# A change to a kernel

A Trainium2 kernel in raw Bass. Each change is traced through the code before it is run; then its result is given, and at the end why.

## The inputs

The reference program's inputs, by name, type and shape:

~~~text
x: float32 [4096, 256]
adj: int32 [4096, 4096]
L0_gnn_W_self: float32 [256, 256]
L0_gnn_b_self: float32 [256]
L0_gnn_W_nb: float32 [256, 256]
L0_gnn_b_nb: float32 [256]
L0_gnn_W_comb: float32 [512, 256]
L0_gnn_b_comb: float32 [256]
L0_ffn_Wg: float32 [256, 8]
L0_ffn_bg: float32 [8]
L0_ffn_W1: float32 [8, 256, 256]
L0_ffn_b1: float32 [8, 256]
L0_ffn_W2: float32 [8, 256, 256]
L0_ffn_b2: float32 [8, 256]
~~~

## The kernel

This version passes the check below. Parts that the changes do not touch are left out, as marked.

~~~python
from contextlib import ExitStack
import concourse.bass as bass
from concourse import mybir
ALU = mybir.AluOpType
ACT = mybir.ActivationFunctionType
AX = mybir.AxisListType
F32 = mybir.dt.float32
F16 = mybir.dt.float16
F8 = mybir.dt.float8e4
I32 = mybir.dt.int32
U32 = mybir.dt.uint32
RED = bass.bass_isa.ReduceOp
P = 128
Q = 32
G = P // Q
EPS = 1e-5
XS = 2.0 ** 11
def gnn_moe_kernel(nc, x, adj, W_self, b_self, W_nb, b_nb, W_comb, b_comb, Wg, bg, W1, b1, W2, b2, out):
    N, D = x.shape
    E, _, H = W1.shape
    NT = N // P
    B = 4
    NG = NT // B
    KT = D // P
    NQ = N // G
    TT = 2 * P
    CAP = N + TT
    ET = -(-((2 * N + E * (TT - 1)) // TT) // B) * B
    DUM = ET - 2 * N // TT
    RW = 2 * D + 2
    assert D == H == 2 * P and N % (G * P) == 0 and E == 8 and B == 4
    xs_dram = nc.dram_tensor("dispatched", (E * CAP + DUM * TT, RW), F16, kind="Internal").ap()
    yp_dram = nc.dram_tensor("pair_out", (2 * N + (E + DUM) * TT, D), F32, kind="Internal").ap()
    x_v = x.rearrange("(g k c e) d -> g k c (e d)", g=G, k=NG, c=Q, e=B)
    out_v = out.rearrange("(g k c e) d -> g k c (e d)", g=G, k=NG, c=Q, e=B)
    adj_v = adj.rearrange("(b k r e) (g j) -> k e g r b j", b=G, k=NG, r=Q, e=B, g=G)
    yp_v = yp_dram[0:2 * N, :].rearrange("(g k c e) d -> g k c (e d)", g=G, k=NG, c=Q, e=2 * B)
    with ExitStack() as ctx:
        def sb(name, shape, dt):
            return ctx.enter_context(nc.sbuf_tensor(name, shape, dt))
        def sem(name):
            return ctx.enter_context(nc.semaphore(name))
        bank = [ctx.enter_context(nc.psum_tensor(f"bank{i}", [P, 512], F32)) for i in range(8)]
# ... lines 44 to 52 left out
        rows = sb("rows", [P, NT * RW], F16)
        row16 = rows[:, :].rearrange("p (t d) -> p t d", t=NT)
        self_sb = rows[:, :].bitcast(F32).rearrange("p (t d) -> p t d", t=NT)
        z_flat = sb("z_flat", [P, NT * (D + 1)], F16)
        z_hi = z_flat[:, :].rearrange("p (t d) -> p t d", t=NT)
        z_lo = sb("z_lo", [P, NT, D], F16)
        stage = sb("stage", [P, 4, 2, NQ], I32)
        mask = sb("mask", [P, 2, G, NQ], F8)
        maskT = sb("maskT", [P, 4, G * NQ], F8)
        w12 = sb("w12", [P, E, 2, 2, KT, H], F16)
        wst = sb("wst", [P, 2, KT, H], F32)
        b1c = sb("b1c", [P, E, KT], F32)
# ... lines 65 to 75 left out
        iota8 = sb("iota8", [P, E], F32)
        region = sb("region", [P, E], F32)
        mhalf = sb("mhalf", [P, B], F32)
        pid = sb("pid", [P, NT, 2], I32)
        st6 = sb("st6", [P, 2, B, 6], F32)
        mv = sb("mv", [P, B, 2], F32)
        ve = sb("ve", [P, 2, NT], F32)
# ... lines 83 to 93 left out
        tidf = sb("tidf", [P, B, 2], F32)
        hot = sb("hot", [P, 2, B, E], F32)
        both = sb("both", [P, B, E], F16)
        base = sb("base", [P, B + 1, E], F16)
# ... lines 98 to 101 left out
        slot = sb("slot", [P, NT, 2], I32)
# ... lines 103 to 118 left out
        s12 = sb("s12", [P, 2], F32)
# ... lines 120 to 127 left out
        texp = sb("texp", [P, ET], F32)
        tjmp = sb("tjmp", [P, ET], F32)
        padf = sb("padf", [P, E], F32)
        tab = sb("tab", [P, 2, ET], I32)
        padrow = sb("padrow", [P, E], I32)
        enum = sb("enum", [P, 4, 2], I32)
        pad = sb("pad", [P, 2, 2 * D], F16)
        padn = sb("padn", [P, E + DUM, 2], I32)
        mask16 = mask[:, :, :, :].rearrange("p a b c -> p (a b c)").bitcast(F16)
        wf = mask16[:, 0:4 * KT * D].rearrange("p (q t n) -> p q t n", q=2, t=KT)
        hl = mask16[:, 4 * KT * D:4 * KT * D + 8 * D].rearrange("p (a n) -> p a n", a=4)
        b2_bc = z_flat[:, :].bitcast(F32)[:, 0:E * H].rearrange("p (e n) -> p e n", e=E)
        ring = stage[:, :, :, :].rearrange("p a b c -> p (a b c)").bitcast(F32)
        cuts = [0]
        def cut(n):
            cuts[0] += n
            assert cuts[0] <= 8 * NQ
            return ring[:, cuts[0] - n:cuts[0]]
# ... lines 146 to 149 left out
        cuts[0] = 0
        R = 4
        erow = cut(R * RW).bitcast(F16).rearrange("p (a s n) -> p a s n", a=R, s=2)
        ehid = cut(2 * TT * KT).rearrange("p (a t n) -> p a t n", a=2, t=KT)
        ehl = cut(2 * TT * KT).bitcast(F16).rearrange("p (a q t n) -> p a q t n", a=2, q=2, t=KT)
        exT = cut(2 * TT * KT).bitcast(F16).rearrange("p (a q n) -> p a (q n)", a=2, q=4)
        tio = cut(ET * E).rearrange("p (t e) -> p t e", t=ET)
# ... lines 157 to 160 left out
        ysb = self_sb[:, 0:2 * R, 0:D].rearrange("p (a s) n -> p a s n", s=2)
# ... lines 162 to 167 left out
        s_w, s_small, s_b12 = sem("weights_loaded"), sem("small_loaded"), sem("expert_biases_loaded")
        s_x = [sem("x0_loaded"), sem("x1_loaded"), sem("x2_loaded"), sem("x_rest_loaded")]
        s_iot, s_b2 = sem("table_iotas"), sem("b2_loaded")
        s_io, s_cst, s_idt, s_pad = sem("iotas"), sem("constants"), sem("identity"), sem("pad_rows")
# ... lines 172 to 181 left out
        s_xh2, s_hi2, s_lo2, s_tp2, s_xT2, s_lgp = (sem(n) for n in (
            "normalised2", "hi2", "lo2", "transposed2", "transposed2_copied", "logits_product"))
        s_lg = sem("logits")
        s_rc, s_both, s_sl, s_rkp, s_slot = (sem(n) for n in ("route_chain", "one_hots", "slot_chain", "ranks", "slots"))
        s_id, s_sc = sem("pair_numbers"), [sem("first_dispatched"), sem("second_dispatched")]
        s_ew, s_emx, s_emr, s_ech, s_es, s_et, s_eh, s_el = (sem(n) for n in (
            "expert_weights_loaded", "expert_max", "expert_max_all", "expert_chain", "expert_scales", "expert_scaled",
            "expert_hi", "expert_lo"))
        s_tot, s_tch, s_tab, s_padw, s_dum = (sem(n) for n in (
            "totals", "table_chain", "tables", "pads_written", "dummies_written"))
        s_wd, s_wx, s_wc, s_wm = sem("logit_gap"), sem("gap_exp"), sem("mix_chain"), sem("mix_weights")
        s_er = [sem(f"expert_rows_loaded{i}") for i in range(R)]
        s_etp, s_idc, s_exT, s_ehp, s_eg, s_ehi, s_elo, s_eyp, s_ey = (sem(n) for n in (
            "e_transposed", "e_numbers_copied", "e_transposed_copied", "e_hidden_product", "e_hidden", "e_hidden_hi", "e_hidden_lo",
            "e_out_product", "e_out"))
        s_ysc = [sem(f"outputs_scattered{i}") for i in range(R)]
        s_yl, s_o1, s_o2, s_out = [sem("pairs_loaded0"), sem("pairs_loaded1")], sem("first_added"), sem("second_added"), sem("out_written")
        class Chain:
            def __init__(self, eng, s, base):
                self.eng, self.s, self.base, self.n = eng, s, base, 0
            def __call__(self, ins):
                self.n += 1
                ins.then_inc(self.s, 1)
                self.eng.wait_ge(self.s, self.base + self.n)
        def flat(a, t):
            return a[:, at(t), :].rearrange("p o n -> p (o n)")
        def spread(a, n=B):
            return a[:, :].rearrange("p (o e) -> p o e", o=1).to_broadcast((P, n, E))
        def at(t, n=1):
            return slice(t, t + n) if isinstance(t, int) else bass.ds(t, n)
        def div(t, u, known, lag, n):
            return (known - lag) // n if known is not None else (B // n) * kreg[0] + (u - lag) // n
        kreg = [None]
        X1, NORM, LOGIT, SCORE, HOT, SLOT = 3, 4, 6, 9, 12, 15
        EMAX, ESCALE, ESPLIT = 4, 5, 6
        GATE_STEPS = NT + SLOT - B + 1
        def steps(eng, step, peel, end, total=None, tail=0):
            total = NT if total is None else total
            for t in range(B * peel):
                step(t, t, t)
            with eng.Fori(peel, total // B - tail) as k:
                kreg[0] = k
                for e in range(B):
                    step(B * k + e, e, None)
            for t in range(total - B * tail, end):
                step(t, t, t)
        def live(known, lag, total=None):
            total = NT if total is None else total
            return known is None or 0 <= known - lag < total
        def write_pads(eng, to, n, s):
            to = to.rearrange("(p s) n -> p s n", s=2)
            eng.dma_start(to[:, :, 0:2 * D], pad[:, :, :]).then_inc(s, 16)
            eng.dma_start(to[:, :, 2 * D:RW].bitcast(I32).rearrange("p s o -> p (s o)"), padn[:, n, :],
                          allow_slow_non_contiguous=True).then_inc(s, 16)
        def load_experts(eng, held, lags, t, u, known):
            kept = {j: r for j, r in held.get("tiles", {}).items() if u > 0}
            held["tiles"] = {}
            for lag in lags:
                if live(known, lag, ET):
                    held[lag] = kept.get(u - lag)
                    if held[lag] is None:
                        held[lag] = eng.value_load(tab[0:1, 1, at(t - lag)], min_val=0, max_val=E - 1)
                    kept[u - lag] = held[lag]
            held["tiles"] = {j: r for j, r in kept.items() if j > u - max(lags)}
        def apart(eng):
            eng.nop(nofuse=True)
        block = ctx.enter_context(nc.Block())
        @block.sync
        def _(sp):
            def load_x(k, s):
                for g in range(G):
                    sp.dma_start(x_sb[Q * g:Q * g + Q, B * k:B * k + B, :].rearrange("p e d -> p (e d)"),
                                 x_v[g, k]).then_inc(s, 16)
            load_x(0, s_x[0])
            for w, m in enumerate((W_self, W_nb)):
                sp.dma_start(wraw[:, w], m.rearrange("(t p) n -> p t n", p=P)).then_inc(s_w, 16)
            sp.dma_start(wraw[:, 2:4].rearrange("p w t n -> p (w t) n"),
                         W_comb.rearrange("(t p) n -> p t n", p=P)).then_inc(s_w, 16)
            for k in range(1, NG):
                load_x(k, s_x[min(k, 3)])
            def load_adj(t, u, known):
                for h in range(2):
                    s = 2 * (u % 2) + h
                    if known is None or known >= 2:
                        sp.wait_ge((s_mD, s_mA)[h], t - 1)
                    for g in range(G):
                        if known is not None:
                            src = adj_v[t // B, t % B, g]
                        else:
                            src = adj_v[bass.ds(kreg[0], 1), u, g].rearrange("o r b j -> (o r) b j")
                        sp.dma_start(stage[Q * g:Q * g + Q, s], src[:, 2 * h:2 * h + 2, :]).then_inc(s_adj[s], 16)
            sp.wait_ge(s_cp, 1)
            sp.wait_ge(s_wf, 2)
            steps(sp, load_adj, 1, NT)
            sp.wait_ge(s_pad, 2)
            sp.wait_ge(s_tab, 2)
            for e in range(E):
                row = sp.value_load(padrow[0:1, e:e + 1], min_val=0, max_val=E * CAP - TT)
                write_pads(sp, xs_dram[bass.ds(row, TT), :], e, s_padw)
            sp.wait_ge(s_padw, 32 * E)
            sp.wait_ge(s_dum, 32 * DUM)
            for c in range(2):
                sp.wait_ge(s_sc[c], 16 * NT)
            def load_rows(t, u, known):
                a = u % R
                if known is None or known >= R:
                    sp.wait_ge(s_etp, t - R + 1)
                    sp.wait_ge(s_idc, t - R + 1)
                    apart(sp)
                row = sp.value_load(tab[0:1, 0, at(t)], min_val=0, max_val=E * CAP + (DUM - 1) * TT)
                sp.dma_start(erow[:, a], xs_dram[bass.ds(row, TT), :].rearrange("(p s) n -> p s n", s=2)).then_inc(s_er[a], 16)
            steps(sp, load_rows, 1, ET, ET)
            for a in range(R):
                sp.wait_ge(s_ysc[a], 32 * (ET // R))
            def load_pairs(k, par, first):
                if not first:
                    sp.wait_ge(s_o2, B * (k - 1))
                    apart(sp)
                for g in range(G):
                    src = yp_v[g, k] if first else yp_v[g, at(k)].rearrange("o c n -> (o c) n")
                    sp.dma_start(yin[Q * g:Q * g + Q, par].rearrange("p e k n -> p (e k n)"), src).then_inc(s_yl[par], 16)
            for k in range(2):
                load_pairs(k, k, True)
            with sp.Fori(1, NG // 2) as kk:
                for par in range(2):
                    load_pairs(2 * kk + par, par, False)
            sp.wait_ge(s_out, 16 * G * NG)
        @block.gpsimd
        def _(pool):
# ... lines 311 to 316 left out
            gp.iota(diff[:, :], [[1, P]], base=0, channel_multiplier=-1).then_inc(s_io, 1)
            gp.memset(mhalf[:, :], -0.5).then_inc(s_io, 1)
            small = dict(channel_multiplier=0, allow_small_or_imprecise_dtypes=True)
            gp.iota(iota8[:, :], [[1, E]], base=0, **small).then_inc(s_io, 1)
            gp.iota(region[:, :], [[CAP, E]], base=0, **small).then_inc(s_io, 1)
            for g in range(G):
                pool.wait_ge(s_io, 4 + g)
                gp.iota(pid[Q * g:Q * g + Q, :, :], [[2 * P, NG], [2, B], [1, 2]], base=2 * NQ * g,
                        channel_multiplier=2 * B).then_inc(s_io, 1)
            pool.wait_ge(s_io, 8)
            gp.memset(pad[:, :, :], 0.0).then_inc(s_pad, 1)
            gp.iota(padn[:, :, :], [[TT, E + DUM], [1, 2]], base=2 * N, channel_multiplier=2).then_inc(s_pad, 1)
            def rstd(k):
                pool.wait_ge(s_ve, k + 1)
                gp.tensor_tensor(rs[:, 0, B * k:B * k + B], ve[:, 0, B * k:B * k + B], mhalf[:, :], ALU.pow).then_inc(s_rs, 1)
            rstd(0)
            pool.wait_ge(s_fmx, 2)
            gp.partition_all_reduce(fmr[:, :], fmx[:, :], P, RED.absmax).then_inc(s_fmr, 1)
            for k in range(1, NG):
                rstd(k)
            for e in range(E):
                pool.dma_start(b1c[:, e, :], b1[e].rearrange("(t p) -> p t", p=P), allow_slow_non_contiguous=True).then_inc(s_b12, 16)
            pool.wait_ge(s_pad, 2)
            for q in range(DUM):
                write_pads(pool, xs_dram[E * CAP + q * TT:E * CAP + (q + 1) * TT, :], E + q, s_dum)
            def expert_load(k):
                if k:
                    pool.wait_ge(s_el, 2 * k)
                for w, m in enumerate((W1, W2)):
                    pool.dma_start(wst[:, w], m[k].rearrange("(t p) n -> p t n", p=P)).then_inc(s_ew, 16)
            def expert_max(k):
                pool.wait_ge(s_emx, k + 1)
                gp.partition_all_reduce(emr[:, :], emx[:, :], P, RED.absmax).then_inc(s_emr, 1)
            def expert_scale(k):
                pool.wait_ge(s_es, k + 1)
                for w in range(2):
                    gp.tensor_scalar(wst[:, w], wst[:, w], s12[:, w:w + 1], None, ALU.mult).then_inc(s_et, 1)
            def expert_split(k):
                pool.wait_ge(s_et, 2 * k + 2)
                for w in range(2):
                    gp.tensor_copy(w12[:, k, w, 0], wst[:, w]).then_inc(s_eh, 1)
                pool.wait_ge(s_eh, 2 * k + 2)
                for w in range(2):
                    gp.tensor_tensor(w12[:, k, w, 1], wst[:, w], w12[:, k, w, 0], ALU.subtract).then_inc(s_el, 1)
            def numbers(k, c):
                gp.tensor_copy(self_sb[:, B * k:B * k + B, D:D + 1].bitcast(I32), pid[:, B * k:B * k + B, c:c + 1]).then_inc(s_id, 1)
            def dispatch(k, c):
                if c == 0:
                    pool.wait_ge(s_lo2, B * k + B)
                    pool.wait_ge(s_hi2, B * k + B)
                    pool.wait_ge(s_slot, k + 1)
                else:
                    pool.wait_ge(s_sc[0], 16 * B * (k + 1))
                numbers(k, c)
                pool.wait_ge(s_id, 2 * k + c + 1)
                for t in range(B * k, B * k + B):
                    gp.indirect_dma_start(
                        out=xs_dram[:, :], out_offset=bass.IndirectOffsetOnAxis(ap=slot[:, t, c:c + 1], axis=0),
                        in_=self_sb[:, t, :].bitcast(F16), in_offset=None).then_inc(s_sc[c], 16)
            expert_load(0)
            for s in range(GATE_STEPS + 1):
                if 0 <= s - X1 < NT:
                    t = s - X1
                    pool.wait_ge(s_ve2, t + 1)
                    gp.tensor_tensor(rs[:, 1, t:t + 1], ve[:, 1, t:t + 1], mhalf[:, 0:1], ALU.pow).then_inc(s_rs2, 1)
                for lag, part in ((EMAX, expert_max), (ESCALE, expert_scale), (ESPLIT, expert_split)):
                    if 0 <= s - lag < NT and (s - lag) % B == 0:
                        part((s - lag) // B)
                        if part is expert_split and s - lag + B < NT:
                            expert_load((s - lag) // B + 1)
                if s == NT + X1:
                    pool.wait_ge(s_mm, NT)
                    gp.iota(q256[:, :, :], [[0, E], [TT, N // TT]], base=0, **small).then_inc(s_iot, 1)
                    gp.iota(tio[:, :, :], [[1, ET], [0, E]], base=0, **small).then_inc(s_iot, 1)
                    pool.dma_start(b2_bc[:, :, :].rearrange("p e n -> p (e n)"),
                                   b2.rearrange("(o e) n -> o (e n)", o=1).to_broadcast((P, E * H))).then_inc(s_b2, 16)
                if s >= SLOT and s % B == SLOT % B:
                    dispatch((s - SLOT) // B, 0)
                if s > SLOT and s % B == (SLOT + 1) % B:
                    dispatch((s - SLOT) // B, 1)
            def scatter(t, u, known):
                if live(known, 3, ET):
                    a = (u - 3) % R
                    pool.wait_ge(s_idc, t - 2)
                    pool.wait_ge(s_ey, t - 2)
                    apart(pool)
                    for s in range(2):
                        gp.indirect_dma_start(
                            out=yp_dram[:, :], out_offset=bass.IndirectOffsetOnAxis(ap=enum[:, a, s:s + 1], axis=0),
                            in_=ysb[:, a, s, :], in_offset=None).then_inc(s_ysc[a], 16)
                if live(known, 0, ET):
                    a = u % R
                    if known is None or known >= R:
                        pool.wait_ge(s_ysc[a], 32 * div(t, u, known, 0, R))
                    pool.wait_ge(s_er[a], 16 * (div(t, u, known, 0, R) + 1))
                    apart(pool)
                    gp.tensor_copy(enum[:, a, :], erow[:, a, :, 2 * D:RW].bitcast(I32).rearrange("p s o -> p (s o)")).then_inc(s_idc, 1)
            steps(pool, scatter, 1, ET + 3, ET)
        @block.scalar
        def _(act):
            sc = nc.scalar
# ... lines 418 to 438 left out
            def main_step(t, u, known):
# ... lines 440 to 447 left out
                if live(known, NORM):
                    act.wait_ge(s_xh2, t - NORM + 1)
                    sc.copy(row16[:, at(t - NORM), 0:D].rearrange("p o d -> p (o d)"), xh[:, (u - NORM) % 2, :]).then_inc(s_hi2, 1)
                if live(known, LOGIT):
                    act.wait_ge(s_tp2, t - LOGIT + 1)
                    if known is None or known - LOGIT >= 4:
                        act.wait_ge(s_lgp, t - LOGIT - 3)
                    sc.copy(xT[:, (u - LOGIT) % 4, :], tps[(u - LOGIT) % 2][:, :]).then_inc(s_xT2, 1)
            act.wait_ge(s_cst, 1)
            act.wait_ge(s_zp, NT)
            steps(act, main_step, 3, NT + LOGIT)
            act.wait_ge(s_wd, 1)
            sc.activation(wexp[:, :], wdif[:, :], ACT.Exp).then_inc(s_wx, 1)
            def expert_step(t, u, known):
                ex = act.value_load(tab[0:1, 1, at(t)], min_val=0, max_val=E - 1)
                if known is None or known >= 2:
                    act.wait_ge(s_elo, t - 1)
                for h in range(KT):
                    act.wait_ge(s_ehp, 2 * t + h + 1)
                    sc.activation(ehid[:, u % 2, h, :], hps[2 * (u % 2) + h][:, 0:TT], ACT.Gelu,
                                  bias=b1c[:, bass.ds(ex, 1), h], scale=sc1[:, bass.ds(ex, 1)]).then_inc(s_eg, 1)
                act.wait_ge(s_eg, 2 * t + 2)
                if known is None or known >= 2:
                    act.wait_ge(s_eyp, t - 1)
                sc.activation(ehl[:, u % 2, 0].rearrange("p t n -> p (t n)"), ehid[:, u % 2].rearrange("p t n -> p (t n)"),
                              ACT.Copy, scale=shs[:, bass.ds(ex, 1)]).then_inc(s_ehi, 1)
            act.wait_ge(s_tab, 2)
            act.wait_ge(s_b12, 16 * E)
            steps(act, expert_step, 1, ET, ET)
            with act.Fori(0, NG) as k:
                act.wait_ge(s_o2, B * k + B)
                for g in range(G):
                    act.dma_start(out_v[g, bass.ds(k, 1)].rearrange("o c n -> (o c) n"),
                                  x_sb[Q * g:Q * g + Q, bass.ds(B * k, B), :].rearrange("p e d -> p (e d)")).then_inc(s_out, 16)
        @block.vector
        def _(dve):
            v = nc.vector
            def stats_a(k):
                for e in range(B):
                    v.bn_stats(st6[:, 0, e, :], flat(x_sb, B * k + e)).then_inc(s_st, 1)
                dve.wait_ge(s_st, 2 * B * k + B)
                for e in range(B):
                    if e == 0:
                        apart(dve)
                    v.bn_aggr(mv[:, e, :], st6[:, 0, e, :]).then_inc(s_st, 1)
                dve.wait_ge(s_st, 2 * B * (k + 1))
                v.tensor_scalar(ve[:, 0, at(B * k, B)], mv[:, :, 1],
                                EPS, XS ** -2, ALU.add, ALU.mult).then_inc(s_ve, 1)
            def stats_b(k):
                dve.wait_ge(s_rs, k + 1)
                v.scalar_tensor_tensor(nbx[:, at(B * k, B)], mv[:, :, 0],
                                       -1.0, rs[:, 0, at(B * k, B)], ALU.mult, ALU.mult).then_inc(s_nb, 1)
            def powers(ch, out_, inv, mx):
                ch(v.tensor_scalar(mx, mx, 1e-30, None, ALU.max))
                ch(v.tensor_scalar(out_.bitcast(U32), mx.bitcast(U32), 0x7F800000, None, ALU.bitwise_and))
                ch(v.reciprocal(inv, out_))
# ... lines 504 to 564 left out
            def main_step(t, u, known):
# ... lines 566 to 601 left out
                if live(known, X1):
# ... lines 603 to 608 left out
                    dve.wait_ge(s_s2, 2 * j + 2)
                    v.tensor_scalar(ve[:, 1, at(j)], mv2[:, r, 1:2], EPS, XS ** -2, ALU.add, ALU.mult).then_inc(s_ve2, 1)
                if u % B == EMAX % B and live(known, EMAX):
                    expert_max(div(t, u, known, EMAX, B))
                if u % B == ESCALE % B and live(known, ESCALE):
                    expert_scales(div(t, u, known, ESCALE, B))
                if live(known, SCORE):
                    i = t - SCORE
                    dve.wait_ge(s_lgp, i + 1)
                    v.scalar_tensor_tensor(lg[:, (u - SCORE) % B, :], lbank[(u - SCORE) % 2][:, 0:E], scw[:, 3:4], bg_bc[:, :],
                                           ALU.mult, ALU.add).then_inc(s_lg, 1)
                if u % B == HOT % B and live(known, HOT):
                    choose(div(t, u, known, HOT, B))
                if u % B == SLOT % B and live(known, SLOT):
                    slots(div(t, u, known, SLOT, B))
            def expert_max(k):
                dve.wait_ge(s_ew, 32 * (k + 1))
                dve.wait_ge(s_b12, 16 * E)
                for w in range(2):
                    v.tensor_reduce(emx[:, w:w + 1], wst[:, w].rearrange("p t n -> p (t n)"), AX.X, ALU.max, apply_absolute_value=True)
                v.tensor_reduce(emx[:, 2:3], flat(b1c, k), AX.X, ALU.max, apply_absolute_value=True).then_inc(s_emx, 1)
            def expert_scales(k):
                dve.wait_ge(s_emr, k + 1)
                ch = Chain(dve, s_ech, 4 * k)
                v.tensor_copy(ecl[:, 0:2], emr[:, 0:2])
                ch(v.scalar_tensor_tensor(ecl[:, 2:3], emr[:, 0:1], float(D), emr[:, 2:3], ALU.mult, ALU.add))
                powers(ch, ep2[:, :], ein[:, :], ecl[:, :])
                v.tensor_scalar(sc1[:, at(k)], ep2[:, 0:1], 2.0 ** -14 / XS, None, ALU.mult)
                v.tensor_scalar(shs[:, at(k)], ein[:, 2:3], 2.0 ** 14, None, ALU.mult)
                v.scalar_tensor_tensor(sc2[:, at(k)], ep2[:, 2:3], 2.0 ** -28, ep2[:, 1:2], ALU.mult, ALU.mult)
                v.tensor_scalar(s12[:, :], ein[:, 0:2], 2.0 ** 14, None, ALU.mult).then_inc(s_es, 1)
            def choose(k):
                dve.wait_ge(s_lg, B * (k + 1))
                if not isinstance(k, int) or k:
                    dve.wait_ge(s_both, k)
                ch = Chain(dve, s_rc, HN * k)
                apart(dve)
                for b_ in range(B):
                    last = v.max(top[:, b_, :], lg[:, b_, :])
                ch(last)
                v.tensor_copy(m12[:, at(B * k, B), :], top[:, :, 0:2])
                for b_ in range(B):
                    last = v.max_index(tidx[:, b_, :], top[:, b_, :], lg[:, b_, :])
                ch(last)
                ch(v.tensor_copy(tidf[:, :, :], tidx[:, :, 0:2]))
                for c in range(2):
                    last = v.tensor_tensor(hot[:, c], spread(iota8), tidf[:, :, c:c + 1].to_broadcast((P, B, E)), ALU.is_equal)
                ch(last)
                ch(v.tensor_tensor(both[:, :, :], hot[:, 0], hot[:, 1], ALU.add))
                ch(v.tensor_copy(base[:, 0, :], base[:, B, :]))
                for b_ in range(B - 1):
                    ch(v.tensor_tensor(base[:, b_ + 1, :], base[:, b_, :], both[:, b_, :], ALU.add))
                v.tensor_tensor(base[:, B, :], base[:, B - 1, :], both[:, B - 1, :], ALU.add).then_inc(s_both, 1)
                assert ch.n == HN
            HN = 6 + B - 1
            def slots(k):
                dve.wait_ge(s_rkp, k + 1)
                ch = Chain(dve, s_sl, 3 * k)
                ch(v.tensor_tensor(rk[:, :, :], rbank[:, 0:B * E].rearrange("p (b e) -> p b e", b=B), spread(region), ALU.add))
                for c in range(2):
                    last = v.tensor_tensor(pick[:, c], hot[:, c], rk[:, :, :], ALU.mult)
                ch(last)
                ch(v.tensor_reduce(slotf[:, :, :], pick[:, :, :, :], AX.X, ALU.add))
                v.tensor_copy(slot[:, at(B * k, B), :].rearrange("p t c -> p c t"), slotf[:, :, :]).then_inc(s_slot, 1)
# ... lines 673 to 694 left out
            def expert_step(t, u, known):
                load_experts(dve, expert_of, (1, 3), t, u, known)
                if live(known, 0, ET):
                    dve.wait_ge(s_etp, t + 1)
                    if known is None or known >= 2:
                        dve.wait_ge(s_ehp, 2 * t - 2)
                    v.tensor_copy(exT[:, u % 2, :], etp16[u % 2]).then_inc(s_exT, 1)
                if live(known, 3, ET):
                    j, a, ex = t - 3, (u - 3) % R, expert_of[3]
                    dve.wait_ge(s_eyp, j + 1)
                    if known is None or known - 3 >= R:
                        dve.wait_ge(s_ysc[a], 32 * div(t, u, known, 3, R))
                    v.scalar_tensor_tensor(ysb[:, a, :, :], fold[(u - 3) % 2][:, :].rearrange("p (s n) -> p s n", s=2),
                                           sc2[:, bass.ds(ex, 1)], b2_bc[:, bass.ds(ex, 1), :].to_broadcast((P, 2, H)),
                                           ALU.mult, ALU.add).then_inc(s_ey, 1)
                if live(known, 1, ET):
                    j, r, ex = t - 1, (u - 1) % 2, expert_of[1]
                    dve.wait_ge(s_ehi, j + 1)
                    v.scalar_tensor_tensor(ehl[:, r, 1].rearrange("p t n -> p (t n)"), ehid[:, r].rearrange("p t n -> p (t n)"),
                                           shs[:, bass.ds(ex, 1)], ehl[:, r, 0].rearrange("p t n -> p (t n)"),
                                           ALU.mult, ALU.subtract).then_inc(s_elo, 1)
            dve.wait_ge(s_b2, 16)
            steps(dve, expert_step, 2, ET + 3, ET)
            def combine(k, kk, par):
                dve.wait_ge(s_yl[par], 16 * G * (kk + 1))
                for e in range(B):
                    t = B * k + e
                    v.scalar_tensor_tensor(flat(x_sb, t), yin[:, par, e, 0, :], wts[:, 0, at(t)], flat(x_sb, t), ALU.mult, ALU.add).then_inc(s_o1, 1)
                for e in range(B):
                    t = B * k + e
                    dve.wait_ge(s_o1, B * (k + 1))
                    v.scalar_tensor_tensor(flat(x_sb, t), yin[:, par, e, 1, :], wts[:, 1, at(t)], flat(x_sb, t), ALU.mult, ALU.add).then_inc(s_o2, 1)
# ... lines 727 to 731 left out
        def _(pe):
            mm = nc.tensor.matmul
            PARTS = ((0, 0), (1, 0), (0, 1))
# ... lines 735 to 779 left out
            def neighbours(u, half):
                n = NT // 2
                for i in range(n * half, n * half + n):
                    a = maskT8[u % 4][:, i // B, :, i % B]
                    mm(acc[u % 2][:, 0:D + 1], a, z_hi[:, i, :], start=(i == 0), stop=False)
                    last = mm(acc[u % 2][:, 0:D], a, z_lo[:, i, :], start=False, stop=(i == NT - 1))
                return last
# ... lines 787 to 831 left out
            def expert_step(t, u, known):
                load_experts(pe, expert_of, (1, 2), t, u, known)
                if live(known, 0, ET):
                    a = u % R
                    pe.wait_ge(s_er[a], 16 * (div(t, u, known, 0, R) + 1))
                    if known is None or known >= 2:
                        pe.wait_ge(s_exT, t - 1)
                    for q in range(2 * KT):
                        for s in range(2):
                            last = nc.tensor.transpose(etp16[u % 2][:, q * TT + s * P:q * TT + s * P + P],
                                                       erow[:, a, s, q * P:q * P + P], ident[:, :])
                    last.then_inc(s_etp, 1)
                if live(known, 1, ET):
                    j, r = t - 1, (u - 1) % 2
                    pe.wait_ge(s_exT, j + 1)
                    if known is None or known - 1 >= 2:
                        pe.wait_ge(s_eg, 2 * j - 2)
                    ex = expert_of[1]
                    for h in range(KT):
                        n = 0
                        for xp, wp in PARTS:
                            for kt in range(KT):
                                w = w12[:, bass.ds(ex, 1), 0, wp, kt, h * P:h * P + P].rearrange("p o n -> p (o n)")
                                last = mm(hps[2 * r + h][:, 0:TT], w, exT[:, r, (xp * KT + kt) * TT:(xp * KT + kt + 1) * TT],
                                          start=(n == 0), stop=(n == 3 * KT - 1))
                                n += 1
                        last.then_inc(s_ehp, 1)
                if live(known, 2, ET):
                    j, r = t - 2, (u - 2) % 2
                    ex = expert_of[2]
                    pe.wait_ge(s_elo, j + 1)
                    if known is None or known - 2 >= 2:
                        pe.wait_ge(s_ey, j - 1)
                    for s in range(2):
                        n = 0
                        for xp, wp in PARTS:
                            for kt in range(KT):
                                w = w12[:, bass.ds(ex, 1), 1, wp, kt, :].rearrange("p o n -> p (o n)")
                                last = mm(fold[r][:, s * H:s * H + H], ehl[:, r, xp, kt, s * P:s * P + P], w,
                                          start=(n == 0), stop=(n == 3 * KT - 1))
                                n += 1
                    last.then_inc(s_eyp, 1)
# ... lines 874 to 876 left out
_INS = ['x', 'adj', 'L0_gnn_W_self', 'L0_gnn_b_self', 'L0_gnn_W_nb', 'L0_gnn_b_nb', 'L0_gnn_W_comb', 'L0_gnn_b_comb',
        'L0_ffn_Wg', 'L0_ffn_bg', 'L0_ffn_W1', 'L0_ffn_b1', 'L0_ffn_W2', 'L0_ffn_b2']
def kernel(**inputs):
# ... lines 880 to 885 left out
    for name in _INS:
        a = _np.ascontiguousarray(inputs[name])
        arrays[f"in_{name}_dram"] = a
        args.append(nc.dram_tensor(f"in_{name}_dram", a.shape, _mybir.dt.from_np(a.dtype), kind="ExternalInput").ap())
    args.append(nc.dram_tensor("out_0_dram", inputs['x'].shape, _mybir.dt.float32, kind="ExternalOutput").ap())
# ... lines 891 to 894 left out
~~~

## The check

Each version is built for the chip and then run in the instruction-level simulator with its race detector on. The run must end, and the outputs must be finite and agree with the reference within bounds. A version can fail by a data race, a semaphore race, a deadlock, NaN or inf, wrong values, a read of memory that it has not written, or a refusal by the build. The simulator fills memory that was never written with NaN and refuses most reads of bytes that still belong to an earlier tile.

## Change 1, to the kernel above

~~~diff
--- before.py
+++ after.py
@@ -27,10 +27,10 @@
     CAP = N + TT
     ET = -(-((2 * N + E * (TT - 1)) // TT) // B) * B
     DUM = ET - 2 * N // TT
-    RW = 2 * D + 2
+    RW = 2 * D + 4
     assert D == H == 2 * P and N % (G * P) == 0 and E == 8 and B == 4
     xs_dram = nc.dram_tensor("dispatched", (E * CAP + DUM * TT, RW), F16, kind="Internal").ap()
-    yp_dram = nc.dram_tensor("pair_out", (2 * N + (E + DUM) * TT, D), F32, kind="Internal").ap()
+    yp_dram = nc.dram_tensor("pair_out", (2 * N, D), F32, kind="Internal").ap()
     x_v = x.rearrange("(g k c e) d -> g k c (e d)", g=G, k=NG, c=Q, e=B)
     out_v = out.rearrange("(g k c e) d -> g k c (e d)", g=G, k=NG, c=Q, e=B)
     adj_v = adj.rearrange("(b k r e) (g j) -> k e g r b j", b=G, k=NG, r=Q, e=B, g=G)
@@ -53,6 +53,7 @@
         rows = sb("rows", [P, NT * RW], F16)
         row16 = rows[:, :].rearrange("p (t d) -> p t d", t=NT)
         self_sb = rows[:, :].bitcast(F32).rearrange("p (t d) -> p t d", t=NT)
+        row32 = rows[:, :].bitcast(I32).rearrange("p (t d) -> p t d", t=NT)
         z_flat = sb("z_flat", [P, NT * (D + 1)], F16)
         z_hi = z_flat[:, :].rearrange("p (t d) -> p t d", t=NT)
         z_lo = sb("z_lo", [P, NT, D], F16)
@@ -76,7 +77,6 @@
         iota8 = sb("iota8", [P, E], F32)
         region = sb("region", [P, E], F32)
         mhalf = sb("mhalf", [P, B], F32)
-        pid = sb("pid", [P, NT, 2], I32)
         st6 = sb("st6", [P, 2, B, 6], F32)
         mv = sb("mv", [P, B, 2], F32)
         ve = sb("ve", [P, 2, NT], F32)
@@ -131,8 +131,8 @@
         tab = sb("tab", [P, 2, ET], I32)
         padrow = sb("padrow", [P, E], I32)
         enum = sb("enum", [P, 4, 2], I32)
-        pad = sb("pad", [P, 2, 2 * D], F16)
-        padn = sb("padn", [P, E + DUM, 2], I32)
+        pad = sb("pad", [P, 2, RW], F16)
+        pad32 = pad[:, :, :].rearrange("p s n -> p (s n)").bitcast(I32).rearrange("p (s n) -> p s n", s=2)
         mask16 = mask[:, :, :, :].rearrange("p a b c -> p (a b c)").bitcast(F16)
         wf = mask16[:, 0:4 * KT * D].rearrange("p (q t n) -> p q t n", q=2, t=KT)
         hl = mask16[:, 4 * KT * D:4 * KT * D + 8 * D].rearrange("p (a n) -> p a n", a=4)
@@ -150,6 +150,7 @@
         cuts[0] = 0
         R = 4
         erow = cut(R * RW).bitcast(F16).rearrange("p (a s n) -> p a s n", a=R, s=2)
+        erow32 = ring[:, 0:R * RW].bitcast(I32).rearrange("p (a s n) -> p a s n", a=R, s=2)
         ehid = cut(2 * TT * KT).rearrange("p (a t n) -> p a t n", a=2, t=KT)
         ehl = cut(2 * TT * KT).bitcast(F16).rearrange("p (a q t n) -> p a q t n", a=2, q=2, t=KT)
         exT = cut(2 * TT * KT).bitcast(F16).rearrange("p (a q n) -> p a (q n)", a=2, q=4)
@@ -183,9 +184,9 @@
             "normalised2", "hi2", "lo2", "transposed2", "transposed2_copied", "logits_product"))
         s_lg = sem("logits")
         s_rc, s_both, s_sl, s_rkp, s_slot = (sem(n) for n in ("route_chain", "one_hots", "slot_chain", "ranks", "slots"))
-        s_id, s_sc = sem("pair_numbers"), [sem("first_dispatched"), sem("second_dispatched")]
-        s_ew, s_emx, s_emr, s_ech, s_es, s_et, s_eh, s_el = (sem(n) for n in (
-            "expert_weights_loaded", "expert_max", "expert_max_all", "expert_chain", "expert_scales", "expert_scaled",
+        s_sc = sem("dispatched")
+        s_ew, s_emx, s_emr, s_ech, s_es, s_eh, s_el = (sem(n) for n in (
+            "expert_weights_loaded", "expert_max", "expert_max_all", "expert_chain", "expert_scales",
             "expert_hi", "expert_lo"))
         s_tot, s_tch, s_tab, s_padw, s_dum = (sem(n) for n in (
             "totals", "table_chain", "tables", "pads_written", "dummies_written"))
@@ -213,7 +214,7 @@
             return (known - lag) // n if known is not None else (B // n) * kreg[0] + (u - lag) // n
         kreg = [None]
         X1, NORM, LOGIT, SCORE, HOT, SLOT = 3, 4, 6, 9, 12, 15
-        EMAX, ESCALE, ESPLIT = 4, 5, 6
+        EMAX, ESCALE, ESPLIT = 1, 2, 3
         GATE_STEPS = NT + SLOT - B + 1
         def steps(eng, step, peel, end, total=None, tail=0):
             total = NT if total is None else total
@@ -228,11 +229,13 @@
         def live(known, lag, total=None):
             total = NT if total is None else total
             return known is None or 0 <= known - lag < total
-        def write_pads(eng, to, n, s):
-            to = to.rearrange("(p s) n -> p s n", s=2)
-            eng.dma_start(to[:, :, 0:2 * D], pad[:, :, :]).then_inc(s, 16)
-            eng.dma_start(to[:, :, 2 * D:RW].bitcast(I32).rearrange("p s o -> p (s o)"), padn[:, n, :],
-                          allow_slow_non_contiguous=True).then_inc(s, 16)
+        def write_pads(eng, experts):
+            eng.wait_ge(s_pad, 2)
+            eng.wait_ge(s_tab, 2)
+            for e in experts:
+                row = eng.value_load(padrow[0:1, e:e + 1], min_val=0, max_val=E * CAP - TT)
+                eng.dma_start(xs_dram[bass.ds(row, TT), :].rearrange("(p s) n -> p (s n)", s=2),
+                              pad[:, :, :].rearrange("p s n -> p (s n)")).then_inc(s_padw, 16)
         def load_experts(eng, held, lags, t, u, known):
             kept = {j: r for j, r in held.get("tiles", {}).items() if u > 0}
             held["tiles"] = {}
@@ -273,15 +276,10 @@
             sp.wait_ge(s_cp, 1)
             sp.wait_ge(s_wf, 2)
             steps(sp, load_adj, 1, NT)
-            sp.wait_ge(s_pad, 2)
-            sp.wait_ge(s_tab, 2)
-            for e in range(E):
-                row = sp.value_load(padrow[0:1, e:e + 1], min_val=0, max_val=E * CAP - TT)
-                write_pads(sp, xs_dram[bass.ds(row, TT), :], e, s_padw)
-            sp.wait_ge(s_padw, 32 * E)
-            sp.wait_ge(s_dum, 32 * DUM)
-            for c in range(2):
-                sp.wait_ge(s_sc[c], 16 * NT)
+            write_pads(sp, range(0, E, 2))
+            sp.wait_ge(s_padw, 16 * E)
+            sp.wait_ge(s_dum, 16 * DUM)
+            sp.wait_ge(s_sc, 16 * 2 * NT)
             def load_rows(t, u, known):
                 a = u % R
                 if known is None or known >= R:
@@ -321,11 +319,12 @@
             gp.iota(region[:, :], [[CAP, E]], base=0, **small).then_inc(s_io, 1)
             for g in range(G):
                 pool.wait_ge(s_io, 4 + g)
-                gp.iota(pid[Q * g:Q * g + Q, :, :], [[2 * P, NG], [2, B], [1, 2]], base=2 * NQ * g,
+                gp.iota(row32[Q * g:Q * g + Q, :, D:D + 1], [[2 * P, NG], [2, B], [0, 1]], base=2 * NQ * g,
                         channel_multiplier=2 * B).then_inc(s_io, 1)
             pool.wait_ge(s_io, 8)
             gp.memset(pad[:, :, :], 0.0).then_inc(s_pad, 1)
-            gp.iota(padn[:, :, :], [[TT, E + DUM], [1, 2]], base=2 * N, channel_multiplier=2).then_inc(s_pad, 1)
+            pool.wait_ge(s_pad, 1)
+            gp.iota(pad32[:, :, D:D + 1], [[1, 2], [0, 1]], base=2 * N, channel_multiplier=2).then_inc(s_pad, 1)
             def rstd(k):
                 pool.wait_ge(s_ve, k + 1)
                 gp.tensor_tensor(rs[:, 0, B * k:B * k + B], ve[:, 0, B * k:B * k + B], mhalf[:, :], ALU.pow).then_inc(s_rs, 1)
@@ -334,11 +333,11 @@
             gp.partition_all_reduce(fmr[:, :], fmx[:, :], P, RED.absmax).then_inc(s_fmr, 1)
             for k in range(1, NG):
                 rstd(k)
-            for e in range(E):
-                pool.dma_start(b1c[:, e, :], b1[e].rearrange("(t p) -> p t", p=P), allow_slow_non_contiguous=True).then_inc(s_b12, 16)
+            pool.dma_start(b1c[:, :, :], b1.rearrange("e (t p) -> p e t", p=P), allow_slow_non_contiguous=True).then_inc(s_b12, 16)
             pool.wait_ge(s_pad, 2)
             for q in range(DUM):
-                write_pads(pool, xs_dram[E * CAP + q * TT:E * CAP + (q + 1) * TT, :], E + q, s_dum)
+                pool.dma_start(xs_dram[E * CAP + q * TT:E * CAP + (q + 1) * TT, :].rearrange("(p s) n -> p (s n)", s=2),
+                               pad[:, :, :].rearrange("p s n -> p (s n)")).then_inc(s_dum, 16)
             def expert_load(k):
                 if k:
                     pool.wait_ge(s_el, 2 * k)
@@ -347,43 +346,25 @@
             def expert_max(k):
                 pool.wait_ge(s_emx, k + 1)
                 gp.partition_all_reduce(emr[:, :], emx[:, :], P, RED.absmax).then_inc(s_emr, 1)
-            def expert_scale(k):
-                pool.wait_ge(s_es, k + 1)
-                for w in range(2):
-                    gp.tensor_scalar(wst[:, w], wst[:, w], s12[:, w:w + 1], None, ALU.mult).then_inc(s_et, 1)
-            def expert_split(k):
-                pool.wait_ge(s_et, 2 * k + 2)
-                for w in range(2):
-                    gp.tensor_copy(w12[:, k, w, 0], wst[:, w]).then_inc(s_eh, 1)
-                pool.wait_ge(s_eh, 2 * k + 2)
-                for w in range(2):
-                    gp.tensor_tensor(w12[:, k, w, 1], wst[:, w], w12[:, k, w, 0], ALU.subtract).then_inc(s_el, 1)
-            def numbers(k, c):
-                gp.tensor_copy(self_sb[:, B * k:B * k + B, D:D + 1].bitcast(I32), pid[:, B * k:B * k + B, c:c + 1]).then_inc(s_id, 1)
-            def dispatch(k, c):
-                if c == 0:
-                    pool.wait_ge(s_lo2, B * k + B)
-                    pool.wait_ge(s_hi2, B * k + B)
-                    pool.wait_ge(s_slot, k + 1)
-                else:
-                    pool.wait_ge(s_sc[0], 16 * B * (k + 1))
-                numbers(k, c)
-                pool.wait_ge(s_id, 2 * k + c + 1)
+            def dispatch(k):
+                pool.wait_ge(s_lo2, B * k + B)
+                pool.wait_ge(s_hi2, B * k + B)
+                pool.wait_ge(s_slot, k + 1)
                 for t in range(B * k, B * k + B):
-                    gp.indirect_dma_start(
-                        out=xs_dram[:, :], out_offset=bass.IndirectOffsetOnAxis(ap=slot[:, t, c:c + 1], axis=0),
-                        in_=self_sb[:, t, :].bitcast(F16), in_offset=None).then_inc(s_sc[c], 16)
+                    for c in range(2):
+                        gp.indirect_dma_start(
+                            out=xs_dram[:, :], out_offset=bass.IndirectOffsetOnAxis(ap=slot[:, t, c:c + 1], axis=0),
+                            in_=self_sb[:, t, :].bitcast(F16), in_offset=None).then_inc(s_sc, 16)
             expert_load(0)
-            for s in range(GATE_STEPS + 1):
+            for s in range(GATE_STEPS):
                 if 0 <= s - X1 < NT:
                     t = s - X1
                     pool.wait_ge(s_ve2, t + 1)
                     gp.tensor_tensor(rs[:, 1, t:t + 1], ve[:, 1, t:t + 1], mhalf[:, 0:1], ALU.pow).then_inc(s_rs2, 1)
-                for lag, part in ((EMAX, expert_max), (ESCALE, expert_scale), (ESPLIT, expert_split)):
-                    if 0 <= s - lag < NT and (s - lag) % B == 0:
-                        part((s - lag) // B)
-                        if part is expert_split and s - lag + B < NT:
-                            expert_load((s - lag) // B + 1)
+                if 0 <= s - EMAX < NT and (s - EMAX) % B == 0:
+                    expert_max((s - EMAX) // B)
+                if 0 <= s - ESPLIT - 1 < NT - B and (s - ESPLIT - 1) % B == 0:
+                    expert_load((s - ESPLIT - 1) // B + 1)
                 if s == NT + X1:
                     pool.wait_ge(s_mm, NT)
                     gp.iota(q256[:, :, :], [[0, E], [TT, N // TT]], base=0, **small).then_inc(s_iot, 1)
@@ -391,27 +372,17 @@
                     pool.dma_start(b2_bc[:, :, :].rearrange("p e n -> p (e n)"),
                                    b2.rearrange("(o e) n -> o (e n)", o=1).to_broadcast((P, E * H))).then_inc(s_b2, 16)
                 if s >= SLOT and s % B == SLOT % B:
-                    dispatch((s - SLOT) // B, 0)
-                if s > SLOT and s % B == (SLOT + 1) % B:
-                    dispatch((s - SLOT) // B, 1)
+                    dispatch((s - SLOT) // B)
             def scatter(t, u, known):
-                if live(known, 3, ET):
-                    a = (u - 3) % R
-                    pool.wait_ge(s_idc, t - 2)
-                    pool.wait_ge(s_ey, t - 2)
-                    apart(pool)
-                    for s in range(2):
-                        gp.indirect_dma_start(
-                            out=yp_dram[:, :], out_offset=bass.IndirectOffsetOnAxis(ap=enum[:, a, s:s + 1], axis=0),
-                            in_=ysb[:, a, s, :], in_offset=None).then_inc(s_ysc[a], 16)
-                if live(known, 0, ET):
-                    a = u % R
-                    if known is None or known >= R:
-                        pool.wait_ge(s_ysc[a], 32 * div(t, u, known, 0, R))
-                    pool.wait_ge(s_er[a], 16 * (div(t, u, known, 0, R) + 1))
-                    apart(pool)
-                    gp.tensor_copy(enum[:, a, :], erow[:, a, :, 2 * D:RW].bitcast(I32).rearrange("p s o -> p (s o)")).then_inc(s_idc, 1)
-            steps(pool, scatter, 1, ET + 3, ET)
+                a = u % R
+                pool.wait_ge(s_idc, t + 1)
+                pool.wait_ge(s_ey, t + 1)
+                apart(pool)
+                for s in range(2):
+                    gp.indirect_dma_start(
+                        out=yp_dram[:, :], out_offset=bass.IndirectOffsetOnAxis(ap=enum[:, a, s:s + 1], axis=0),
+                        in_=ysb[:, a, s, :], in_offset=None, bounds_check=2 * N - 1, oob_is_err=False).then_inc(s_ysc[a], 16)
+            steps(pool, scatter, 1, ET, ET)
         @block.scalar
         def _(act):
             sc = nc.scalar
@@ -453,9 +424,17 @@
                     if known is None or known - LOGIT >= 4:
                         act.wait_ge(s_lgp, t - LOGIT - 3)
                     sc.copy(xT[:, (u - LOGIT) % 4, :], tps[(u - LOGIT) % 2][:, :]).then_inc(s_xT2, 1)
+                if u % B == ESPLIT % B and live(known, ESPLIT):
+                    expert_hi(div(t, u, known, ESPLIT, B))
+            def expert_hi(k):
+                act.wait_ge(s_es, k + 1)
+                for w in range(2):
+                    sc.activation(w12[:, at(k), w, 0].rearrange("p o t n -> p (o t n)"), wst[:, w].rearrange("p t n -> p (t n)"),
+                                  ACT.Copy, scale=s12[:, w:w + 1]).then_inc(s_eh, 1)
             act.wait_ge(s_cst, 1)
             act.wait_ge(s_zp, NT)
             steps(act, main_step, 3, NT + LOGIT)
+            write_pads(act, range(1, E, 2))
             act.wait_ge(s_wd, 1)
             sc.activation(wexp[:, :], wdif[:, :], ACT.Exp).then_inc(s_wx, 1)
             def expert_step(t, u, known):
@@ -472,7 +451,7 @@
                 sc.activation(ehl[:, u % 2, 0].rearrange("p t n -> p (t n)"), ehid[:, u % 2].rearrange("p t n -> p (t n)"),
                               ACT.Copy, scale=shs[:, bass.ds(ex, 1)]).then_inc(s_ehi, 1)
             act.wait_ge(s_tab, 2)
-            act.wait_ge(s_b12, 16 * E)
+            act.wait_ge(s_b12, 16)
             steps(act, expert_step, 1, ET, ET)
             with act.Fori(0, NG) as k:
                 act.wait_ge(s_o2, B * k + B)
@@ -612,6 +591,8 @@
                     expert_max(div(t, u, known, EMAX, B))
                 if u % B == ESCALE % B and live(known, ESCALE):
                     expert_scales(div(t, u, known, ESCALE, B))
+                if u % B == ESPLIT % B and live(known, ESPLIT):
+                    expert_lo(div(t, u, known, ESPLIT, B))
                 if live(known, SCORE):
                     i = t - SCORE
                     dve.wait_ge(s_lgp, i + 1)
@@ -623,7 +604,7 @@
                     slots(div(t, u, known, SLOT, B))
             def expert_max(k):
                 dve.wait_ge(s_ew, 32 * (k + 1))
-                dve.wait_ge(s_b12, 16 * E)
+                dve.wait_ge(s_b12, 16)
                 for w in range(2):
                     v.tensor_reduce(emx[:, w:w + 1], wst[:, w].rearrange("p t n -> p (t n)"), AX.X, ALU.max, apply_absolute_value=True)
                 v.tensor_reduce(emx[:, 2:3], flat(b1c, k), AX.X, ALU.max, apply_absolute_value=True).then_inc(s_emx, 1)
@@ -637,6 +618,13 @@
                 v.tensor_scalar(shs[:, at(k)], ein[:, 2:3], 2.0 ** 14, None, ALU.mult)
                 v.scalar_tensor_tensor(sc2[:, at(k)], ep2[:, 2:3], 2.0 ** -28, ep2[:, 1:2], ALU.mult, ALU.mult)
                 v.tensor_scalar(s12[:, :], ein[:, 0:2], 2.0 ** 14, None, ALU.mult).then_inc(s_es, 1)
+            def expert_lo(k):
+                dve.wait_ge(s_eh, 2 * k + 2)
+                for w in range(2):
+                    v.scalar_tensor_tensor(w12[:, at(k), w, 1].rearrange("p o t n -> p (o t n)"),
+                                           wst[:, w].rearrange("p t n -> p (t n)"), s12[:, w:w + 1],
+                                           w12[:, at(k), w, 0].rearrange("p o t n -> p (o t n)"),
+                                           ALU.mult, ALU.subtract).then_inc(s_el, 1)
             def choose(k):
                 dve.wait_ge(s_lg, B * (k + 1))
                 if not isinstance(k, int) or k:
@@ -651,6 +639,7 @@
                     last = v.max_index(tidx[:, b_, :], top[:, b_, :], lg[:, b_, :])
                 ch(last)
                 ch(v.tensor_copy(tidf[:, :, :], tidx[:, :, 0:2]))
+                v.tensor_copy(row32[:, at(B * k, B), D + 1:D + 2], tidf[:, :, 0:1])
                 for c in range(2):
                     last = v.tensor_tensor(hot[:, c], spread(iota8), tidf[:, :, c:c + 1].to_broadcast((P, B, E)), ALU.is_equal)
                 ch(last)
@@ -713,6 +702,11 @@
                     v.scalar_tensor_tensor(ehl[:, r, 1].rearrange("p t n -> p (t n)"), ehid[:, r].rearrange("p t n -> p (t n)"),
                                            shs[:, bass.ds(ex, 1)], ehl[:, r, 0].rearrange("p t n -> p (t n)"),
                                            ALU.mult, ALU.subtract).then_inc(s_elo, 1)
+                    a = (u - 1) % R
+                    if known is None or known - 1 >= R:
+                        dve.wait_ge(s_ysc[a], 32 * div(t, u, known, 1, R))
+                    v.scalar_tensor_tensor(enum[:, a, :], erow32[:, a, :, D + 1], texp[:, at(j)], erow32[:, a, :, D],
+                                           ALU.not_equal, ALU.add).then_inc(s_idc, 1)
             dve.wait_ge(s_b2, 16)
             steps(dve, expert_step, 2, ET + 3, ET)
             def combine(k, kk, par):
~~~

### Trace

1. Hunks in diff order.
 - `RW` becomes 516 halves; `yp_dram` shrinks to 2N rows.
 - `row32` is an int view of `rows`. `pid` and `padn` go, `pad` becomes whole rows with view `pad32`, and `erow32` views `erow`.
 - `s_id` and `s_et` go, and `s_sc` becomes one semaphore. The expert lags become 1, 2, 3.
 - `write_pads` is shared by SP (even experts) and ACT (odd). SP's totals become `16 * E`, `16 * DUM`, `16 * 2 * NT`.
 - The iotas write `row32` and `pad32`, and `b1c` comes by one DMA.
 - Pool loses scale, split, `numbers` and the `enum` copy, and both dispatches go together. Scatter gets a bounds check.
 - ACT gains `expert_hi`. DVE gains `expert_lo`, the `row32` expert write and the `enum` computation.

2. Sizes. `expert_max` runs for k = 0..NT/B-1 and must cover E = 8, so NT = 32, N = 4096, NQ = 1024. ET = 39 rounded up to 40, DUM = 8. The visible cuts are 2064 + 3*1024 + 320 = 5456 words of 8192, only 8 more than before. `rows` grows by 128 bytes and `pad` by 16; `pid` frees 256 and `padn` 128. Space closes.

3. Views. A row is 516 halves = 258 words: D = 256 words of payload, then words 256 and 257. `erow` is the first cut after `cuts[0] = 0`, so `ring[:, 0:R * RW]` is the same bytes, and a=4, s=2 leaves n = 258. The transposes read halves 0..511 only, and `ysb` stops at `0:D`. The integers never enter arithmetic as fp16.

4. Pair numbers. A token is 1024g + 128k + 4c + e by `x_v`. The iota gives 2048g + 256k + 8c + 2e, twice the token. Its output is [32, 32, 1] against 8*4*1 elements. The waits `4 + g` step past each increment, and `wait_ge(s_io, 8)` precedes every dispatch on Pool, so completion is waited for, as the Trainium skill's GPSIMD page asks across Q7 cores. The other visible writers of `rows` stay out of word 256; some writers are left out.

5. Who writes word D+1 before dispatch? `choose` does `v.tensor_copy(row32[:, at(B * k, B), D + 1:D + 2], tidf[:, :, 0:1])` after `ch` on `tidf`; both sides are [P, 4, 1]. It carries no increment, but later DVE instructions of `choose` and `slots` are waited for before `s_slot`, DVE is FIFO, and `dispatch` waits `s_slot` k+1. In pads that word is 0 from the memset; `pool.wait_ge(s_pad, 1)` puts the iota after it.

6. Are two dispatches of one row at once a conflict? They only read the row, and each lands in its own slot. SP waits 16*2*32 = 1024, the full total. Pads cover 256 rows after each expert's count, disjoint from slots. `s_padw`: four DMAs on SP and four on ACT give 128 = `16 * E`. `s_dum`: eight give 128. Source and destination are [128, 1032] each.

7. Could ACT's `write_pads` block? It waits `s_tab` 2 before the `s_wx` activation, which formerly came first. If DVE waited for `s_wx` before raising `s_tab`, both would stop. Those DVE lines are left out, and the printed lines show no such wait. The question stays open but unsupported.

8. Expert pipeline, k = 0. DVE step 1 waits `s_ew` 32 and `s_b12` 16, both issued by Pool before its loop. Pool s=1 reduces on `s_emx`; DVE step 2 waits `s_emr` and raises `s_es`; ACT step 3 writes hi and raises `s_eh` to 2; DVE step 3 writes lo and raises `s_el` to 2; Pool s=4 waits 2 and loads expert 1. Pool s=3 and s=4 first wait `s_ve2` 1 and 2, raised in DVE steps 3 (before `expert_lo`) and 4.
 DVE step 5 then finds `s_ew` 64. The last load is at s=28 for expert 7, and ACT's last split is t=31, inside 38 steps.

9. Does ACT step 7 close a loop with DVE step 7? `expert_hi(1)` sits after ACT's waits for `s_xh2` 4 and `s_tp2` 2; DVE's `expert_lo(1)` precedes SCORE. `s_tp2` needs PE to have transposed tile 1, an older tile. The PE order inside a step is left out, so this rests on the lags: ACT copies tile 1 at step 5, two steps before step 7. No visible edge returns to DVE's later part of the step.

10. Buffers of the split. `wst` is reloaded after `s_el`, and DVE raised that after waiting `s_eh`, so both readers are done. `s12` for expert k+1 is written on DVE after `expert_lo(k)`. DVE's own read of `s12` is ordered through `s_es`, ACT and `s_eh`. The ACT Copy takes a [P, 1] scale and writes fp16 SBUF, which the Trainium skill's ScalarE page allows. The lo value is wst*s12 - hi, the same arithmetic as before. `s_el` still reaches 16.

11. `b1c`: [128, 8, 2] on both sides; 2048 element runs are 128 per engine over 16. One increment of 16 matches both printed waits.

12. `enum` on DVE. For tile j the block follows the wait on `s_ehi` j+1, which follows PE's `s_er` wait through `s_etp`, `s_exT` and `s_ehp`. SP refills the slot only after `s_idc` t-R+1, so tile t-4 has been read.
 Slot reuse: j=4 is step 5, waiting `s_ysc[0]` at 32*((5-1)//4) = 32. In the loop with u=0, j = 4k-1, slot 3, and the wait is 32*(k-1): tiles 3..4k-5 are complete. Tile j-4's `s_ey` was issued at step j-1, before step j+1, so no hang. The last tile, j=39 at step 40, waits 32*9.

13. Value of `enum`: (first expert != texp) + 2*token gives 2*token for the first choice and 2*token+1 for the second. Integers stay below 8448, exact in the fp32 ALU. All operands are SBUF at partition 0, two int tensors and one fp32 [P, 1] scalar. How `texp` is formed is left out, and an offset from the expert number that `tab` carries for the registers is not shown.

14. Pads give 8192..8447, plus at most 1. All exceed `bounds_check=2 * N - 1`, so with `oob_is_err=False` they are skipped and the smaller `yp_dram` suffices. Every real pair row is written before SP's `32 * (ET // R)` waits; whether skipped rows affect the increment is not shown here, and 32 per tile is assumed by every wait.

15. Scatter on Pool runs t = 0..39 and waits `s_idc` and `s_ey` t+1, covering both operands. DVE produces idc(t) two steps before ey(t).

16. Weighing: no visible line breaks order, shape or value. The riskiest new access is DVE's read of `erow32` with its write of `enum`, closed by `dve.wait_ge(s_ysc[a], 32 * div(t, u, known, 1, R))` and SP's `s_idc` wait. The remaining doubts are the unseen place of the `s_wx` wait and the unseen `texp`. A pass is forecast.

Verdict before the run: it passes the check (chance of passing: 77 in 100).

### Result

The version passed the check.

## Why change 1 passed

A near version deadlocked:

~~~text
DeadlockException: Deadlock detected!
simulate(): machine quiescent with 15 timeline(s) still parked — deadlock:
  The program has branches, so an instruction said to be still to come may never run.
  Core 0: DVE is stuck at I-2334 (TensorReduce, kernel.py:609): expert_biases_loaded (Sem102) is 16 and must be >= 128. Everything found on this core that adds to it has run; PL I-645 (DMACopy, kernel.py:336) is the last in program order.
  Core 0: ACT is stuck at I-1309 (Activation, kernel.py:432): expert_scales (Sem169) is 
~~~

From that version to this one:

~~~diff
--- before.py
+++ after.py
@@ -452,5 +452,5 @@
                               ACT.Copy, scale=shs[:, bass.ds(ex, 1)]).then_inc(s_ehi, 1)
             act.wait_ge(s_tab, 2)
-            act.wait_ge(s_b12, 16 * E)
+            act.wait_ge(s_b12, 16)
             steps(act, expert_step, 1, ET, ET)
             with act.Fori(0, NG) as k:
@@ -605,5 +605,5 @@
             def expert_max(k):
                 dve.wait_ge(s_ew, 32 * (k + 1))
-                dve.wait_ge(s_b12, 16 * E)
+                dve.wait_ge(s_b12, 16)
                 for w in range(2):
                     v.tensor_reduce(emx[:, w:w + 1], wst[:, w].rearrange("p t n -> p (t n)"), AX.X, ALU.max, apply_absolute_value=True)
~~~

The easiest place to break was the count on `s_b12`. The change replaces eight `b1c` loads, each adding 16, with one `pool.dma_start(b1c[:, :, :], ...)` that ends in `.then_inc(s_b12, 16)`. The semaphore can therefore reach only 16, where it used to reach 128. In this version `expert_max` says `dve.wait_ge(s_b12, 16)`, and ACT says `act.wait_ge(s_b12, 16)` before its expert tiles, so both waits can be met.

The near version differs only in those two lines, which kept `16 * E`, or 128. Its message shows DVE at a TensorReduce with `expert_biases_loaded` at 16, needing 128, and every increment found already run. ACT is parked on `expert_scales`. That most likely is `act.wait_ge(s_es, k + 1)` in `expert_hi`, since DVE cannot reach `expert_scales` to raise it. ACT's own stale bias wait stands later in its program and would also have been unreachable (not run).

The rule comes from the code and the message: a wait must not ask for more than the sum of its increments. The Trainium skill's DMA page adds that the full 16 of one DMA means its data has landed, so 16 is sufficient here.

On a chip. No chip run of this version is shown, and a pass in the simulator leaves that open.

The trace in hindsight. The forecast was right. Step 11 decided it: one increment of 16 matches both waits; step 8 carries 16 into the first DVE trip. Step 16 named `enum` as the riskiest access instead, although the near run broke on the bias count.

Step 13 is false in "Integers stay below 8448": pads reach 8192 + 255 = 8447, and adding 1 gives 8448, as step 14 implies. That is still exact and above the bound 8191.

Steps 7, 9 and 13 rested partly on left-out lines, and step 14 on the treatment of skipped rows. The pass settles, for the simulator only, that the unseen `s_wx` wait closes no cycle, that `texp` gives accepted values and that 32 per tile arrives.

To carry over. When several DMAs on one semaphore are merged into one, add up the increments that remain and compare that total with every wait on the semaphore, on every engine.
